# A change to a kernel

A Trainium2 kernel in raw Bass. Each change is traced through the code before it is run; then its result is given, and at the end why.

## The inputs

From the reference program:

~~~python
kernel_name = 'mk_adj_resnorm_d4_adj_512_6e130a'
~~~

The reference program's inputs, by name, type and shape:

~~~text
x: float32 [128, 64, 512]
adj: int32 [64, 64]
L0_gnn_W: float32 [512, 1024]
L0_gnn_b: float32 [512]
L1_gnn_W_heads: float32 [4, 512, 512]
L1_gnn_a_heads: float32 [4, 1024]
L1_gnn_W_out: float32 [2048, 512]
L1_gnn_a_out: float32 [1024]
L1_gnn_w1: float32 [512, 512]
L1_gnn_b1: float32 [512]
L1_gnn_w2: float32 [512, 512]
L1_gnn_b2: float32 [512]
L1_gnn_ln_gamma: float32 [512]
L1_gnn_ln_beta: float32 [512]
L2_gnn_W: float32 [512, 512]
L2_gnn_a_src: float32 [512]
L2_gnn_a_dst: float32 [512]
L3_gnn_W: float32 [512, 512]
L3_gnn_a_src: float32 [512]
L3_gnn_a_dst: float32 [512]
~~~

## The kernel

This version passes the check below. Parts that the changes do not touch are left out, as marked.

~~~python
from contextlib import ExitStack
import concourse.bass as bass
from concourse import mybir
F32 = mybir.dt.float32
F32R = mybir.dt.float32r
I32 = mybir.dt.int32
ALU = mybir.AluOpType
ACT = mybir.ActivationFunctionType
AX_X = mybir.AxisListType.X
P = 128
D = 512
KC = D // P
NODES = 64
HEADS = 4
# ... lines 15 to 19 left out
def ge(eng, sem, value):
    if not isinstance(value, int) or value > 0:
        eng.wait_ge(sem, value)
# ... lines 23 to 34 left out
class Attention:
    def __init__(self, nc, ctx, name, heads, slope, scores_psum, turned_psum, mask=None, f_parts=1):
        def sb(n, shape, dt=F32):
            return ctx.enter_context(nc.sbuf_tensor(f"{name}_{n}", shape, dt))
        def sem(n):
            return ctx.enter_context(nc.semaphore(f"{name}_{n}"))
# ... lines 41 to 56 left out
        self.f_ready, self.diag_ready, self.scores_done = sem("f_ready"), sem("diag_ready"), sem("scores_done")
# ... lines 58 to 64 left out
    def pool_diag(self, nc, pool, t, i64):
        pool.wait_ge(self.f_ready, self.f_parts * (t + 1))
        ge(pool, self.scores_done, t)
        shape = [P, self.heads, NODES]
        nc.gpsimd.tensor_tensor(self.diag[:], i64[:, None, :].to_broadcast(shape),
                                self.f[:, 0:self.heads, None].to_broadcast(shape),
                                ALU.mult).then_inc(self.diag_ready, 1)
# ... lines 72 to 76 left out
    def dve_before_exp(self, nc, dve, t, fill):
        shape = [P, self.heads, NODES]
        dve.wait_ge(self.scores_done, t + 1)
        dve.wait_ge(self.f_ready, self.f_parts * (t + 1))
# ... lines 81 to 85 left out
        nc.vector.scalar_tensor_tensor(self.e2[:], self.e1[:], self.slope, self.e1[:], ALU.mult, ALU.max
# ... lines 87 to 111 left out
    def dve_after_exp(self, nc, dve, t, gate=None):
# ... lines 113 to 118 left out
        if gate is not None:
            dve.wait_ge(self.inverted, t + 1)
            nc.vector.tensor_tensor(self.inv[:], self.inv[:], gate[:], ALU.mult).then_inc(self.gated, 1)
    def pool_prob(self, nc, pool, t, gate=None):
        if gate is not None:
            pool.wait_ge(self.gated, t + 1)
        else:
            pool.wait_ge(self.inverted, t + 1)
        pool.wait_ge(self.exp_ready, t + 1)
        ge(pool, self.turned_done, t)
        for g in range(2):
            ins = nc.gpsimd.tensor_tensor(self.prob[:, :, g, :], self.ex[:],
                                          self.inv[:, :, None].to_broadcast([P, self.heads, NODES]), ALU.mult)
        ins.then_inc(self.prob_ready, 1)
# ... lines 133 to 146 left out
class Norm:
    def __init__(self, nc, ctx, name, shifted=False):
        def sb(n, shape):
            return ctx.enter_context(nc.sbuf_tensor(f"{name}_{n}", shape, F32))
        def sem(n):
            return ctx.enter_context(nc.semaphore(f"{name}_{n}"))
# ... lines 153 to 170 left out
    def pool_rstd(self, nc, pool, t, used, consts):
# ... lines 172 to 174 left out
        if self.shifted:
            nc.gpsimd.tensor_tensor(self.less[:], self.mv[:, 0:1], consts[:, 2:3], ALU.mult
# ... lines 177 to 181 left out
        if self.shifted:
            pool.wait_ge(self.rstd_ready, t + 1)
            pool.wait_ge(self.less_ready, t + 1)
            nc.gpsimd.tensor_tensor(self.shift[:], self.less[:], self.rstd[:], ALU.mult
                                    ).then_inc(self.shift_ready, 1)
def gnn_stack_kernel(nc, x, adj, W0T, b0, Wh, ah, Wo, ao, w1, b1, w2, b2, gamma, beta,
# ... lines 188 to 198 left out
    with ExitStack() as top:
        def sb(n, shape, dt=F32):
            return top.enter_context(nc.sbuf_tensor(n, shape, dt))
# ... lines 202 to 220 left out
        with ExitStack() as ctx:
            def sb(n, shape, dt=F32):
                return ctx.enter_context(nc.sbuf_tensor(n, shape, dt))
            def sem(n):
                return ctx.enter_context(nc.semaphore(n))
# ... lines 226 to 249 left out
            turn = [ctx.enter_context(nc.psum_tensor(f"turn0{b}", [P, KC, P], F32)) for b in range(2)]
# ... lines 251 to 375 left out
            def _(act):
# ... lines 377 to 387 left out
                def step(t, b, more=True):
                    if more:
# ... lines 390 to 401 left out
            def _(dve):
# ... lines 403 to 408 left out
                nc.vector.tensor_scalar(bias23[:], adj_f[:], 0.0, MASKED_L23, ALU.is_equal, ALU.mult
# ... lines 410 to 416 left out
                nc.vector.tensor_scalar(db[:], db[:], deg[:], None, ALU.mult).then_inc(setup_step, 1)
                dve.wait_ge(setup_step, 6)
                nc.vector.tensor_scalar(gate[:], none[:], -1.0, 1.0, ALU.mult, ALU.add).then_inc(setup_step, 1)
# ... lines 420 to 433 left out
                def step(t, r, q, G):
# ... lines 435 to 440 left out
                    nc.vector.scalar_tensor_tensor(z[:], wi_psum[b][:], deg[:], xb[:], ALU.mult, ALU.add
# ... lines 442 to 448 left out
                    if q is not None and b == 1:
                        dve.wait_ge(pair_loaded, pairs(q, r))
                        dve.wait_ge(v_loaded, 16 * q + 16)
                        for k in range(2):
                            ge(dve, v_part, 2 * q + k)
                            if r == 1 and k == 0:
                                ge(dve, v_kept, G)
                            nc.vector.tensor_tensor_reduce(
                                out=junk[:], in0=v_stage[:], in1=a_pair[:, k, :], scale=1.0, scalar=0.0,
                                op0=ALU.mult, op1=ALU.add,
                                accum_out=v_sums[:, r // 2, k:k + 1]).then_inc(v_part, 1)
                        if r == GROUP - 1:
                            dve.wait_ge(v_part, 2 * q + 2)
                            nc.vector.tensor_copy(v_cols[:, bass.ts(G, KC), :], v_sums[:]).then_inc(v_kept, 1)
                    dve.wait_ge(norm.rstd_ready, t + 1)
                    ge(dve, x1_out[b], 16 * (t // 2) if isinstance(t, int) else 8 * (t - b))
                    nc.vector.tensor_scalar(x1[b][:], z[:], norm.mv[:, 0:1], norm.rstd[:],
                                            ALU.subtract, ALU.mult).then_inc(x1_ready, 1)
                def pairs(q, r):
                    return 32 * (q // KC + 1) if isinstance(q, int) else 8 * (q - r // 2) + 32
                groups(dve, step)
            @block.tensor
            def _(pe):
                def turn_x(t, r):
                    pe.wait_ge(loaded[r % XR], count(t, r % XR))
                    ge(pe, xT_lo_ready, t - 1)
                    for c in range(KC):
                        ins = nc.tensor.transpose(turn[r % 2][:, c, :], xt[r % XR][:, c * P:(c + 1) * P], ident[:])
                    ins.then_inc(xT_done, 1)
                def products(t, r):
                    b = r % 2
                    pe.wait_ge(xT_hi_ready, t + 1)
                    pe.wait_ge(xT_lo_ready, t + 1)
                    ge(pe, wj_ready, t)
                    for part in range(2):
                        if isinstance(t, int) and t == 0:
                            pe.wait_ge(w0_lo_ready, part + 1)
                        chunks = [(c, KC + c) for c in range(2 * part, 2 * part + 2)]
                        ins = product(nc, wj_psum[:], xT[b], w0, chunks, first=part == 0, last=part == 1)
                    ins.then_inc(wj_done, 1)
                    ge(pe, own_ready, t - 1)
                    for part in range(2):
                        if isinstance(t, int) and t == 0:
                            pe.wait_ge(w0_lo_ready, part + 3)
                        chunks = [(c, c) for c in range(2 * part, 2 * part + 2)]
                        ins = product(nc, wi_psum[b][:], xT[b], w0, chunks, first=part == 0, last=part == 1)
                    ins.then_inc(wi_done, 1)
                    pe.wait_ge(wj_ready, t + 1)
                    ge(pe, z_ready, t - 1)
                    nc.tensor.matmul(nb_psum[b][:], adj_T[:], wj[:], start=True, stop=True).then_inc(nb_done, 1)
                pe.wait_ge(consts_set, 8)
                pe.wait_ge(bd_ready, 2)
                nc.tensor.transpose(nb_psum[1][:, 0:P], adj_bd[:], ident[:]).then_inc(bd_turned, 1)
                turn_x(0, 0)
                pe.wait_ge(adj_T_ready, 1)
                for r in range(UN):
                    turn_x(r + 1, r + 1)
                    products(r, r)
                with pe.Fori(1, T // UN - 1) as g:
                    t = g * UN
                    for r in range(UN):
                        if r < UN - 1:
                            turn_x(t + (r + 1), r + 1)
                        else:
                            turn_x(t + UN, 0)
                        products(t + r, r)
                for r in range(UN):
                    if r < UN - 1:
                        turn_x(T - UN + r + 1, r + 1)
                    products(T - UN + r, r)
        with ExitStack() as ctx:
            def sb(n, shape, dt=F32):
                return ctx.enter_context(nc.sbuf_tensor(n, shape, dt))
            def sem(n):
                return ctx.enter_context(nc.semaphore(n))
            def pb(n, shape):
                return ctx.enter_context(nc.psum_tensor(n, shape, F32))
            xin = sb("xin", [P, D])
            xT = (sb("xT_hi", [P, KC, P], F32R), sb("xT_lo", [P, KC, P], F32R))
            wh = sb("wh", [P, HEADS, D])
            who = sb("who", [P, D])
            ex = [sb(f"ex{b}", [P, D]) for b in range(2)]
            hv = [sb(f"hv{b}", [P, D]) for b in range(2)]
            hT = [(sb(f"hT_hi{b}", [P, KC, P], F32R), sb(f"hT_lo{b}", [P, KC, P], F32R)) for b in range(2)]
            attT = sb("attT", [P, D])
            junk = sb("junk", [P, D])
# ... lines 535 to 541 stand in the diff
            smallp = pb("smallp", [P, D])
            up = [pb(f"up{b}", [P, D]) for b in range(3)]
            U_HEAD, U_OUT = [0, 1, 2, 0], 1
            SO, SH, ST = NODES, P, 3 * P
            first_sem = sem("first_of_layer1")
            at = Attention(nc, ctx, "ah", HEADS, SLOPE_L1, smallp[:, SH:SH + HEADS * NODES], turn[:],
                           mask=mask1, f_parts=NV)
            ao_ = Attention(nc, ctx, "ao", 1, SLOPE_L1, smallp[:, SO:SO + NODES],
                            smallp[:, ST:ST + P].rearrange("p (h n) -> p h n", h=1), mask=mask1)
            a_loaded, v_diag_ready, v_spread, v_ready, terms_ready = (
                sem("a_loaded"), sem("v_diag_ready"), sem("v_spread"), sem("v_ready"), sem("terms_ready"))
            xin_loaded, xT_done, xT_hi_ready, xT_lo_ready = (
                sem("xin_loaded"), sem("xT_done"), sem("xT_hi_ready"), sem("xT_lo_ready"))
            wh_done, wh_ready, u_done, ex_ready, neg_ready, hv_ready, hT_hi_ready, hT_lo_ready = (
                sem("wh_done"), sem("wh_ready"), sem("u_done"), sem("ex_ready"), sem("neg_ready"),
                sem("hv_ready"), sem("hT_hi_ready"), sem("hT_lo_ready"))
            wo_done, who_ready, fo_part, uo_done, exo_ready, nego_ready, att_ready = (
                sem("wo_done"), sem("who_ready"), sem("fo_part"), sem("uo_done"), sem("exo_ready"),
                sem("nego_ready"), sem("att_ready"))
            layer1_sems = range(first_sem.num, att_ready.num + 1)
            block = ctx.enter_context(nc.Block())
            def run(eng, step):
                step(0, True, False, False)
                step(1, True, True, False)
                step(2, True, True, True)
                with eng.Fori(3, T - 1) as n:
                    step(n, True, True, True)
                step(T - 1, True, True, True)
                step(T, False, True, True)
                step(T + 1, False, False, True)
            @block.sync
            def _(sp):
                sp.dma_start(xin[:], rows(x1_rows, 0)).then_inc(xin_loaded, 16)
                sp.dma_start(ao_row[:], ao.partition_broadcast(P).rearrange("p (k o) -> p k o", o=D)
                             ).then_inc(a_loaded, 16)
                def store(t):
                    sp.wait_ge(att_ready, t + 1)
                    sp.dma_start(rows(att_rows, t), attT[:]).then_inc(att_stored, 16)
                def load(n):
                    multiplied = NV * n
                    sp.wait_ge(terms_ready, multiplied)
                    sp.wait_ge(xT_done, n)
                    sp.dma_start(xin[:], rows(x1_rows, n)).then_inc(xin_loaded, 16)
                load(1)
                load(2)
                with sp.Fori(2, T - 1) as n:
                    load(n + 1)
                    store(n - 2)
                for t in range(T - 3, T):
                    store(t)
                sp.wait_ge(att_stored, 16 * T)
            @block.gpsimd
            def _(pool):
                nc.gpsimd.sem_clear(layer0_sems)
                at.pool_zero(nc)
                ao_.pool_zero(nc)
                def products_of(t, ks):
                    for k in ks:
# ... lines 600 to 607 stand in the diff
                    if heads:
                        at.pool_diag(nc, pool, n, i64)
                    if more:
                        products_of(n + 1, range(0, 4))
# ... lines 612 to 622 stand in the diff
                run(pool, step)
            @block.scalar
            def _(act):
                def x_hi(t):
                    act.wait_ge(xT_done, t + 1)
                    ge(act, wh_done, 4 * t)
# ... lines 629 to 639 stand in the diff
                        k = 4 * (n - 1) + h
                        act.wait_ge(u_done, k + 1)
                        ge(act, hv_ready, k - 1)
                        nc.scalar.activation(ex[h % 2][:], up[U_HEAD[h]][:], ACT.Exp).then_inc(ex_ready, 1)
                    if heads:
                        act.wait_ge(wh_done, 4 * n + h + 1)
                        ge(act, u_done, 4 * (n - 1) + h + 1)
                        nc.scalar.copy(wh[:, h, :], whp[h % 2][:]).then_inc(wh_ready, 1)
                    if sums:
                        act.wait_ge(hv_ready, k + 1)
                        ge(act, wo_done, k - 1)
                        nc.scalar.copy(hT[h % 2][0][:].rearrange("p c n -> p (c n)"), hv[h % 2][:]
                                       ).then_inc(hT_hi_ready, 1)
# ... lines 653 to 671 stand in the diff
                        dots(n + 1, (4, 5))
                    head(n, 3, heads, sums)
                    if more:
                        dots(n + 1, (6, 7))
                    if outs:
                        ge(act, uo_done, n - 2)
                        ao_.act_turned(nc, act, n - 2)
                    if heads and not (isinstance(n, int) and n == T - 1):
                        x_hi(n + 1)
                    if heads:
                        ge(act, u_done, 4 * n)
                        at.act_turned(nc, act, n)
                    if outs:
                        act.wait_ge(uo_done, n - 1)
                        ge(act, att_ready, n - 2)
                        act.wait_ge(ao_.f_ready, n - 1)
                        nc.scalar.activation(junk[:], up[U_OUT][:], ACT.Exp).then_inc(exo_ready, 1)
                x_hi(0)
                for k in range(NV):
                    act.wait_ge(v_spread, k + 1)
                    nc.scalar.copy(v_row[:, k, :], up[k % 2][:]).then_inc(v_ready, 1)
                    if k:
                        dots(0, (k - 1,))
                dots(0, (NV - 1,))
                run(act, step)
            @block.vector
            def _(dve):
                for k in range(NV):
                    h, half = k % HEADS, 1 - k // HEADS
                    ge(dve, v_spread, k - 1)
                    nc.vector.tensor_tensor(hv[k % 2][:].rearrange("p (c n) -> p c n", c=KC),
                                            ident[:, None, :].to_broadcast([P, KC, P]),
                                            v_cols[:, h * KC:(h + 1) * KC, half:half + 1]
                                            .to_broadcast([P, KC, P]), ALU.mult).then_inc(v_diag_ready, 1)
                dve.wait_ge(a_loaded, 16)
                def x_lo(t):
                    dve.wait_ge(xT_hi_ready, t + 1)
                    nc.vector.tensor_tensor(xT[1][:], turn[:], xT[0][:].bitcast(F32), ALU.subtract
                                            ).then_inc(xT_lo_ready, 1)
                def negative(k, h):
                    dve.wait_ge(ex_ready, k + 1)
                    nc.vector.tensor_scalar(ex[h % 2][:], ex[h % 2][:], 1.0, -1.0, ALU.min, ALU.add
                                            ).then_inc(neg_ready, 1)
                    dve.wait_ge(neg_ready, k + 1)
                    ge(dve, hT_lo_ready, k - 1)
                    nc.vector.tensor_tensor(hv[h % 2][:], up[U_HEAD[h]][:], ex[h % 2][:], ALU.max
                                            ).then_inc(hv_ready, 1)
                def low(k, h):
                    dve.wait_ge(hT_hi_ready, k + 1)
                    nc.vector.tensor_tensor(hT[h % 2][1][:].rearrange("p c n -> p (c n)"), hv[h % 2][:],
                                            hT[h % 2][0][:].bitcast(F32).rearrange("p c n -> p (c n)"),
                                            ALU.subtract).then_inc(hT_lo_ready, 1)
                def step(n, heads, sums, outs):
                    k = 4 * (n - 1)
                    if sums:
                        negative(k, 0)
                        low(k, 0)
                    if outs:
                        dve.wait_ge(who_ready, n - 1)
                        ge(dve, ao_.diag_ready, n - 2)
                        ge(dve, ao_.summed, n - 2)
                        ge(dve, att_ready, n - 2)
                        nc.vector.tensor_tensor_reduce(
                            out=junk[:], in0=who[:], in1=ao_row[:, 0, :], scale=1.0, scalar=0.0,
                            op0=ALU.mult, op1=ALU.add, accum_out=ao_.f[:, 1:2]).then_inc(fo_part, 1)
                        dve.wait_ge(fo_part, n - 1)
                        nc.vector.tensor_tensor_reduce(
                            out=junk[:], in0=who[:], in1=ao_row[:, 1, :], scale=1.0, scalar=0.0,
                            op0=ALU.mult, op1=ALU.add, accum_out=ao_.f[:, 0:1]).then_inc(ao_.f_ready, 1)
                    if heads:
                        at.dve_before_exp(nc, dve, n, fill1)
                    if sums:
                        negative(k + 1, 1)
                        low(k + 1, 1)
                    if outs:
                        ao_.dve_before_exp(nc, dve, n - 2, fill1)
                    if heads:
                        at.dve_after_exp(nc, dve, n)
                    if sums:
                        negative(k + 2, 2)
                    if outs:
                        ao_.dve_after_exp(nc, dve, n - 2)
                    if sums:
                        low(k + 2, 2)
                        negative(k + 3, 3)
                        low(k + 3, 3)
                    if heads and not (isinstance(n, int) and n == T - 1):
                        x_lo(n + 1)
                    if outs:
# ... lines 761 to 770 left out
            def _(pe):
                def turn_x(t):
                    pe.wait_ge(xin_loaded, 16 * t + 16)
                    ge(pe, at.turned_ready, 2 * (t - 1))
                    for c in range(KC):
                        ins = nc.tensor.transpose(turn[:, c, :], xin[:, c * P:(c + 1) * P], ident[:])
                    ins.then_inc(xT_done, 1)
                def sums_of(m, h):
# ... lines 779 to 784 left out
                    for c in range(KC):
                        ins = nc.tensor.matmul(up[U_HEAD[h]][:, c * P:(c + 1) * P],
                                               wh[:, h, c * P:(c + 1) * P], at.turned[:, h, :],
# ... lines 788 to 799 left out
                def step(n, heads, sums, outs):
# ... lines 801 to 804 left out
                    for h in range(HEADS):
                        if sums:
                            if h == 0:
                                pe.wait_ge(at.turned_ready, 2 * n)
# ... lines 809 to 813 left out
                        if h == 0:
                            if outs:
                                out_part(k - 1, 3)
                            if heads:
                                ge(pe, ao_.turned_ready, 2 * (n - 2))
                                at.pe_scores(nc, pe, n, same_graph)
                        else:
# ... lines 821 to 824 left out
                            if outs and h == 1:
                                ge(pe, at.summed, n + 1 if heads else T)
                                ao_.pe_scores(nc, pe, n - 2, same_graph)
                            if outs and h == 2:
                                pe.wait_ge(ao_.summed, n - 1)
                                ao_.pe_turn(nc, pe, n - 2, ident)
                    if outs:
                        pe.wait_ge(ao_.turned_ready, 2 * (n - 1))
                        if sums:
                            pe.wait_ge(hv_ready, k + 2)
                        for c in range(KC):
                            ins = nc.tensor.matmul(up[U_OUT][:, c * P:(c + 1) * P], who[:, c * P:(c + 1) * P],
                                                   ao_.turned[:, 0, :], start=True, stop=True)
                        ins.then_inc(uo_done, 1)
                    if heads:
                        if not (isinstance(n, int) and n == T - 1):
                            pe.wait_ge(xT_lo_ready, n + 2)
                        at.pe_turn(nc, pe, n, ident)
                turn_x(0)
                for k in range(NV):
# ... lines 845 to 854 left out
        with ExitStack() as ctx:
            def sb(n, shape, dt=F32):
                return ctx.enter_context(nc.sbuf_tensor(n, shape, dt))
            def sem(n):
                return ctx.enter_context(nc.semaphore(n))
            def pb(n, shape):
                return ctx.enter_context(nc.psum_tensor(n, shape, F32))
# ... lines 862 to 885 left out
            class Gat:
                def __init__(self, name, q, base, tp):
# ... lines 888 to 891 left out
                    self.v_row = sb(name + "_v_row", [P, 2, D])
                    self.terms = sb(name + "_terms", [P, 2, D])
# ... lines 894 to 961 left out
            def _(pool):
# ... lines 963 to 969 left out
                def terms(g, t, k, x, ready):
# ... lines 971 to 973 left out
                    ge(pool, g.att.f_ready, 2 * t + k - 1)
                    nc.gpsimd.tensor_tensor(g.terms[:, k, :], x, g.v_row[:, k, :], ALU.mult
                                            ).then_inc(g.terms_ready, 1)
                def diag(g, t):
                    pool.wait_ge(g.att.f_ready, 2 * t + 1)
                    ge(pool, g.att.scores_done, t)
                    nc.gpsimd.tensor_tensor(g.att.diag[:, 0, :], i64[:],
                                            g.att.f[:, 0:1].to_broadcast([P, NODES]), ALU.mult
                                            ).then_inc(g.att.diag_ready, 1)
                def step(n, r):
# ... lines 984 to 989 left out
                    if live(n, 3):
                        for k in range(2):
                            terms(g3, n - 3, k, x3[(r - 3) % 2][:], g2.x_ready)
                    if live(n, 2):
                        g2.att.pool_prob(nc, pool, n - 2, gate)
                    if live(n, 1):
                        terms(g2, n - 1, 0, x2[(r - 1) % R][:], x2_ready)
                    if live(n, 3):
                        diag(g3, n - 3)
                    if live(n, 1):
                        terms(g2, n - 1, 1, x2[(r - 1) % R][:], x2_ready)
# ... lines 1001 to 1004 left out
                    if live(n, 3):
                        g3.att.pool_prob(nc, pool, n - 3, gate)
# ... lines 1007 to 1018 left out
            def _(act):
# ... lines 1020 to 1035 left out
                def dots(g, t):
                    ge(act, g.att.summed, t)
                    ge(act, g.att.diag_ready, t)
                    for k in range(2):
                        act.wait_ge(g.terms_ready, 2 * t + k + 1)
                        nc.scalar.activation(g.terms[:, k, :], g.terms[:, k, :], ACT.Identity,
                                             accum_out=g.att.f[:, k:k + 1]).then_inc(g.att.f_ready, 1)
                def normalise(norm, t, z, x, ready):
                    act.wait_ge(norm.shift_ready, t + 1)
                    nc.scalar.activation(x, z, ACT.Identity, scale=norm.rstd[:], bias=norm.shift[:]
                                         ).then_inc(ready, 1)
                def step(n, r):
# ... lines 1048 to 1067 left out
                    if live(n, 3):
                        dots(g3, n - 3)
# ... lines 1070 to 1077 left out
                    if live(n, 1):
                        dots(g2, n - 1)
# ... lines 1080 to 1086 left out
                def behind(g, k):
                    weights_hi(k)
                    for s in range(2):
                        act.wait_ge(g.v_spread, s + 1)
                        nc.scalar.copy(g.v_row[:, s, :], g.sums[:]).then_inc(g.v_ready, 1)
# ... lines 1092 to 1096 left out
            def _(dve):
# ... lines 1098 to 1102 left out
                def behind(g, k):
                    for s in range(2):
# ... lines 1105 to 1107 left out
                        nc.vector.tensor_tensor(diag_v[s][:], ident[:, None, :].to_broadcast([P, KC, P]),
                                                v_cols[:, first:first + KC, s:s + 1]
                                                .to_broadcast([P, KC, P]), ALU.mult
# ... lines 1111 to 1116 left out
                def scores(g, t):
                    a = g.att
                    dve.wait_ge(a.scores_done, t + 1)
                    dve.wait_ge(a.f_ready, 2 * t + 2)
                    nc.vector.scalar_tensor_tensor(a.e1[:, 0, :], a.scores_psum, a.f[:, 1:2], bias23[:],
                                                   ALU.add, ALU.add).then_inc(a.summed, 1)
                def leaky(g, t):
# ... lines 1124 to 1126 left out
                    nc.vector.scalar_tensor_tensor(a.e2[:], a.e1[:], SLOPE_L23, a.e1[:], ALU.mult, ALU.max
# ... lines 1128 to 1139 left out
                def step(n, r):
# ... lines 1141 to 1156 left out
                    if live(n, 1):
                        dve.wait_ge(n_y.mv_ready, n)
                        nc.vector.scalar_tensor_tensor(y[:], y[:], n_y.mv[:, 0:1], gamma_row[:],
                                                       ALU.subtract, ALU.mult).then_inc(scaled, 1)
                    if live(n, 1):
# ... lines 1162 to 1165 left out
                        nc.vector.scalar_tensor_tensor(z1[:], y[:], n_y.rstd[:], x1b[:], ALU.mult, ALU.add
# ... lines 1167 to 1326 left out
~~~

## The check

Each version is built for the chip and then run in the instruction-level simulator with its race detector on. The run must end, and the outputs must be finite and agree with the reference within bounds. A version can fail by a data race, a semaphore race, a deadlock, NaN or inf, wrong values, a read of memory that it has not written, or a refusal by the build. The simulator fills memory that was never written with NaN and refuses most reads of bytes that still belong to an earlier tile. The race detector takes semaphore waits and drains, with what follows from them, as order. Queue order serves between TensorE's matmuls and transposes, except in the row-tile case below; on another engine it does not order a compute instruction's write after an earlier compute instruction's read, whatever the distance. It also counts as data races, when nothing orders them, two engines on one PSUM bank and 32-partition quadrant, reads included; two matmuls from different row tiles of one tiling mode into one bank and quadrant; and two Pool instructions in which different Q7 cores both read or both write the same 16 partitions, the cores being counted from each operand's start partition. A wait on an engine's compute instruction covers its earlier compute instructions. Most reads of SBUF or PSUM bytes last written under another tensor's name are refused, padding included.

## Change 1, to the kernel above

~~~diff
--- before.py
+++ after.py
@@ -535,7 +535,8 @@
             ao_row = sb("ao_row", [P, 2, D])
             NV = 2 * HEADS
             v_row = sb("v_row", [P, NV, D])
-            terms = sb("terms", [P, 2, D])
+            TR = 4
+            terms = sb("terms", [P, TR, D])
             whp = [pb(f"whp{b}", [P, D]) for b in range(2)]
             wop = pb("wop", [P, D])
             turn = pb("turn", [P, HEADS, P])
@@ -600,8 +601,8 @@
                         if isinstance(t, int) and t == 0:
                             pool.wait_ge(v_ready, k + 1)
                         pool.wait_ge(xin_loaded, 16 * t + 16)
-                        ge(pool, at.f_ready, NV * t + k - 1)
-                        nc.gpsimd.tensor_tensor(terms[:, k % 2, :], xin[:], v_row[:, k, :], ALU.mult
+                        ge(pool, at.f_ready, NV * t + k - TR + 1)
+                        nc.gpsimd.tensor_tensor(terms[:, k % TR, :], xin[:], v_row[:, k, :], ALU.mult
                                                 ).then_inc(terms_ready, 1)
                 def step(n, heads, sums, outs):
                     more = heads and not (isinstance(n, int) and n == T - 1)
@@ -612,11 +613,9 @@
                     if outs:
                         ao_.pool_diag(nc, pool, n - 2, i64)
                     if more:
-                        products_of(n + 1, range(4, 6))
+                        products_of(n + 1, range(4, NV))
                     if heads:
                         at.pool_prob(nc, pool, n)
-                    if more:
-                        products_of(n + 1, range(6, NV))
                     if outs:
                         ao_.pool_prob(nc, pool, n - 2)
                 products_of(0, range(NV))
@@ -629,11 +628,11 @@
                     nc.scalar.copy(xT[0][:], turn[:]).then_inc(xT_hi_ready, 1)
                 def dots(t, ks):
                     for k in ks:
-                        if k == ks[0]:
+                        if k == 0:
                             ge(act, at.summed, t)
                             ge(act, at.diag_ready, t)
                         act.wait_ge(terms_ready, NV * t + k + 1)
-                        nc.scalar.activation(terms[:, k % 2, :], terms[:, k % 2, :], ACT.Identity,
+                        nc.scalar.activation(terms[:, k % TR, :], terms[:, k % TR, :], ACT.Identity,
                                              accum_out=at.f[:, k:k + 1]).then_inc(at.f_ready, 1)
                 def head(n, h, heads, sums):
                     if sums:
@@ -653,19 +652,23 @@
                 def step(n, heads, sums, outs):
                     more = heads and not (isinstance(n, int) and n == T - 1)
                     head(n, 0, heads, sums)
+                    if more:
+                        dots(n + 1, (0,))
                     if outs:
                         act.wait_ge(wo_done, 4 * (n - 1))
                         ge(act, uo_done, n - 2)
                         ge(act, ao_.f_ready, n - 2)
                         nc.scalar.copy(who[:], wop[:]).then_inc(who_ready, 1)
                     head(n, 1, heads, sums)
+                    if more:
+                        dots(n + 1, (1,))
                     if heads:
                         at.act_exp(nc, act, n)
                     if more:
-                        dots(n + 1, (0, 1))
+                        dots(n + 1, (2,))
                     head(n, 2, heads, sums)
                     if more:
-                        dots(n + 1, (2, 3))
+                        dots(n + 1, (3,))
                     if outs:
                         ao_.act_exp(nc, act, n - 2)
                     if more:
~~~

### Trace

1. The hunks in order.
- Hunk 1: `TR = 4` is new, and `terms` goes from `[P, 2, D]` to `[P, TR, D]`, F32, in SBUF.
- Hunk 2: in `products_of` the wait becomes `ge(pool, at.f_ready, NV * t + k - TR + 1)` and the slot becomes `k % TR`.
- Hunk 3: Pool's second batch becomes `range(4, NV)`, ahead of `at.pool_prob(nc, pool, n)`; the batch `range(6, NV)` behind it goes.
- Hunk 4: in `dots` the guard becomes `if k == 0:` and the slot `k % TR`. It touches `at.summed`, `at.diag_ready`, `terms_ready`, `at.f`, `at.f_ready`.
- Hunk 5: ACT's `dots(n + 1, (0, 1))` and `dots(n + 1, (2, 3))` are split and spread. `(0,)` now follows `head(n, 0)`, before the `who` copy; `(1,)` follows `head(n, 1)`; `(2,)` follows `at.act_exp`; `(3,)` follows `head(n, 2)`.

2. Space and names. One row of `terms` is 512 x 4 = 2048 bytes per partition, so the growth is 4 KiB. The full total cannot be formed because lines 202 to 220 are left out. `TR` is assigned in the enclosing scope before the nested functions that use it run. Operands keep their shapes `[P, D]` and stay in SBUF, which Pool and ACT can both reach. No legality issue arises.

3. Ring reuse: does Pool overwrite a slot that ACT still reads? Product number m = 8t + k goes to slot k % 4, and since 8 is a multiple of 4 that is m % 4. The earlier user is m - 4, and its `dots` brings `f_ready` to m - 3. The wait is for 8t + k - 4 + 1 = m - 3. For t = 0, k = 3 the value is 0 and `ge` skips it; k = 4 waits for 1, the end of dots 0 on slot 0. For t = 1, k = 0 it waits for 5, the end of dots 4 on slot 0. For the last tile, k = 7 waits for 8(T-1) + 4. The count is exact, and the ACT instruction both reads and rewrites its slot before incrementing, so write-after-read is closed.

4. Does ACT read a product before it exists? `act.wait_ge(terms_ready, NV * t + k + 1)` remains per k, and Pool increments `terms_ready` once per product, so m + 1 covers product m.

5. Is `at.f[:, k]` overwritten too early for k > 0 now that only k == 0 carries the guard? The readers of tile t-1's `f` are DVE's e1 instructions (`summed`) and Pool's diag (`diag_ready`). ACT waits for both counts at k = 0, and its later dots of that tile come behind that wait on the same sequencer. A passed wait stays passed. In the prologue `dots(0, ...)` the values are 0. That is ordered.

6. Now the liveness of Pool. Step n: `pool_diag(n)` waits for f_ready 8(n+1). Products 0 to 3 of n+1 wait for at most 8(n+1), already met. Then `ao_.pool_diag(n-2)` waits for `ao_.f_ready` n-1. Products 4 to 7 wait for 8(n+1)+1 to 8(n+1)+4, which are dots 0 to 3 of n+1. Dots 3 sits on ACT behind `at.act_exp(n)` and `head(n, 2)`. `pool_prob(n)` is now behind those. Whether `head(n, 2)` could in turn need `pool_prob(n)`: the heads' `u_done` 4(n-1)+h+1 belongs to tile n-1, so for it `pool_prob(n-1)` serves. No cycle from the printed waits here.

7. The moved `dots(n + 1, (0,))` on ACT. Its guard is `ge(act, at.summed, t)` with t = n + 1. In which instruction does `at.summed` reach n + 1? It belongs to `at.dve_before_exp(nc, dve, n, fill1)`, which waits `dve.wait_ge(self.scores_done, t + 1)` and forms e1; lines 81 to 85 hold the increment and are left out. The counterpart `scores` in the last vector block, which takes a `Gat`, increments `a.summed` on e1, and PE's `ge(pe, at.summed, n + 1 if heads else T)` confirms one count per tile. It cannot come before the scores of tile n. The question is then what DVE must pass before it.

8. Step 0 by hand (heads only). ACT: `head(0, 0)` copies `wh` after `wh_done` 1; `dots(1, (0,))` waits for summed 1 and diag_ready 1. DVE's step 0 begins at once with `at.dve_before_exp(0)`. Pool gives diag 0 and products of tile 1. PE's `pe_scores(0)` follows at h == 0. From the printed lines it advances.

9. Step 1 (heads, sums). ACT: `head(1, 0)` ends after `hv_ready` 1 with hT_hi. `dots(2, (0,))` waits for summed 2. DVE: `negative(0, 0)`, `low(0, 0)`, needing hT_hi_ready 1, which ACT has given; no outs; then `dve_before_exp(1)`. No printed wait closes a cycle.

10. Step 2 (heads, sums, outs; k = 4). ACT's order now is `head(2, 0)`, then `dots(3, (0,))` because `more` holds (T - 1 exceeds 2, as the loop `Fori(3, T - 1)` and the stores require), and only after it the `outs` block with `nc.scalar.copy(who[:], wop[:]).then_inc(who_ready, 1)`. `dots(3, (0,))` waits for `at.summed` >= 3.

11. DVE in step 2: `negative(4, 0)` and `low(4, 0)` run on what `head(2, 0)` gave. Then, since outs, `dve.wait_ge(who_ready, n - 1)`, that is who_ready >= 1. `at.dve_before_exp(nc, dve, 2, fill1)`, which raises summed to 3, stands after it in DVE's program.

12. Can who_ready be 1 already? The only printed increment is ACT's copy under `if outs`, and steps 0 and 1 have outs False. Step 2's own copy is the first. Can summed be 3 already? It needs tile 2's e1, after scores_done 3, on DVE behind the who wait. So ACT waits for DVE's summed 3 while holding the `who` copy behind it, and DVE waits for who_ready 1 while holding e1 of tile 2 behind it. Waits on one sequencer are passed in program order, so neither can skip ahead. Each engine blocks for ever.

13. Did the earlier order have this? Formerly the `who` copy came before `head(n, 1)`, and the first dots of n+1 came after `at.act_exp(n)`, so who_ready preceded the summed wait. The cycle comes from placing `dots(n + 1, (0,))` ahead of the copy.

14. Remaining place: `dots(n + 1, (1,))`, `(2,)`, `(3,)` carry only `terms_ready` waits for products 1 to 3, which Pool makes right after `pool_diag(n)`. They add no further cycle.

15. Weighing: ring counts, accumulator reuse and operands all hold. The cycle between ACT at `ge(act, at.summed, 3)` and DVE at `who_ready` >= 1 in step 2 holds on every schedule, and no race was found ahead of it. The forecast is a deadlock in layer 1's third step.

Verdict before the run: it deadlocks (chance of passing: 3 in 100).

### Result

The version deadlocked.

~~~text
DeadlockException: Deadlock detected!
simulate(): machine quiescent with 10 timeline(s) still parked — deadlock:
  Core 0: DVE waits for ACT, ACT waits for DVE.
  The program has branches, so an instruction said to be still to come may never run.
  Core 0: DVE is stuck at I-3220 (CustomDveAnt, kernel.py:737): who_ready (Sem192) is 0 and must be >= 1. ACT I-2813 (TensorCopy, kernel.py:661) would add 1, but comes 2 instructions after I-2810, where ACT is stuck; 4 more instructions would add to it.
  Core 0: ACT is stuck at I-2810 (EventSemaphore, just before kernel.py:635): ah_summed (Sem146) is 2 and must be >= 3. DVE I-3226 (TensorTensor, kernel.py:82) would add 1, but comes 5 instructions after I-3220, where DVE is stuck; 2 more instructions would add to it.
  Core 0: PL is stuck at I-2540 (TensorTensor, kernel.py:69): ao_f_ready (Sem159) is 0 and must be >= 1. DVE I-9182 (ISA, kernel.py:741) would add 1, but comes 3 instructions after I-3220, where DVE is stuck; 4 more instructions would add to it.
  Core 0: PE is stuck at I-3824 (EventSemaphore, just before kernel.py:32): who_ready (Sem192) is 0 and must be >= 1. ACT I-2813 (TensorCopy, kernel.py:661) would add 1, but come
~~~

## Trying a fix

Steps 10 to 13 found this cycle. ACT at kernel.py:635 has `ah_summed` 2 and needs 3 (Sem146); DVE at kernel.py:737 has `who_ready` 0 and needs 1 (Sem192). `dots(n + 1, (0,))` must follow the `who` copy. PL and the PE line, which is cut, are followers.

~~~diff
--- before.py
+++ after.py
@@ -653,6 +653,4 @@
                     more = heads and not (isinstance(n, int) and n == T - 1)
                     head(n, 0, heads, sums)
-                    if more:
-                        dots(n + 1, (0,))
                     if outs:
                         act.wait_ge(wo_done, 4 * (n - 1))
@@ -660,4 +658,6 @@
                         ge(act, ao_.f_ready, n - 2)
                         nc.scalar.copy(who[:], wop[:]).then_inc(who_ready, 1)
+                    if more:
+                        dots(n + 1, (0,))
                     head(n, 1, heads, sums)
                     if more:
~~~

The copy now gives `who_ready` n - 1 before ACT asks for `at.summed` n + 1, so DVE can reach e1 of tile n. Its scores come at PE's h == 0, ahead of anything `head(n, 1)` supplies in the printed lines. Ring counts and space stay. The risk is a second cycle hidden by the first, through `pool_prob` behind products 4 to 7 or a left-out PE wait; the printed waits show none. Chance of passing: 88 in 100.

The patched version passed the check.

The run confirms that the new order of copy and `dots(n + 1, (0,))` ends the deadlock, with no race behind it; the patched version was not run on a chip. The patch cures the fault and adds no wait. It gives up only the place ahead of the `who` copy; ring, Pool order and the other moved `dots` stay. Behind `head(n, 1)`, beside `(1,)`, is another place free of this cycle.

## Why change 1 failed

The rule that decides the case: an engine passes its waits in program order, so an increment behind a wait cannot help to satisfy it. Before the change, ACT's `who` copy stood ahead of its first `dots` of tile n + 1, which kept DVE free to reach e1. The Trainium skill's page on debugging hangs lists an unsatisfiable set of semaphore waits as a cause, so a chip would hang too (not run).

The trace in hindsight. Steps 10 to 13 decided it and hold.

Step 7 left the increment of `at.summed` to left-out lines; the message settles it as a DVE instruction that adds 1. Steps 8 and 9 judged from the printed lines alone that steps 0 and 1 advance; the failing run got through both to the stop in step 2. Step 6 found no cycle over `pool_prob(n)` behind product 7. The failing run could not settle that for later steps; the patched version keeps this Pool order and ran to its end, which does. The ring counts and the single guard of steps 3 to 5 hold on recount, and the patched version passed with them.

To carry over. When an instruction carrying a cross-engine wait is moved earlier on its queue, list the increments it now stands ahead of, and check, in each kind of step (start, full and tail), whether the increment it waits for needs one of them first, directly or through other engines. Here the first step with all stages live showed it.
